# A change to a kernel

A Trainium2 kernel in raw Bass. Each change is traced through the code before it is run; then its result is given, and at the end why.

## The inputs

From the reference program:

~~~python
kernel_name = 'mk_gnn_ffn_d1_gnn_r32_9a3ad0'
~~~

The reference program's inputs, by name, type and shape:

~~~text
x: float32 [10000, 512]
src: int32 [10000]
dst: int32 [10000]
L0_gnn_Ws: float32 [8, 512, 64]
L0_gnn_Wb: float32 [8, 64]
L0_gnn_a_w: float32 [8, 128]
L0_gnn_a_b: float32 [8]
L0_ffn_w_up: float32 [64, 512]
L0_ffn_w_down: float32 [512, 64]
~~~

## The kernel

This version passes the check below. Parts that the changes do not touch are left out, as marked.

~~~python
import itertools
from contextlib import ExitStack
import concourse.bass as bass
from concourse import mybir
ALU = mybir.AluOpType
ACT = mybir.ActivationFunctionType
AX = mybir.AxisListType
F32 = mybir.dt.float32
F32R = mybir.dt.float32r
BF16 = mybir.dt.bfloat16
I32 = mybir.dt.int32
P = 128
BIG = 1.0e30
FAR = 20000
# ... lines 15 to 22 left out
class Chain:
    def __init__(self, eng, sem):
        self.eng, self.sem, self.base, self.n = eng, sem, 0, 0
    def mark(self, ins):
        ins.then_inc(self.sem, 1)
        self.n += 1
        return self.base + self.n
    def need(self, mark):
        self.eng.wait_ge(self.sem, mark)
    def link(self, ins):
        self.need(self.mark(ins))
    def enter(self, turn, per):
        self.start, self.per = self.base + self.n, per
        self.base, self.n = turn * per + self.start, 0
    def leave(self, turns):
        assert self.n == self.per, f"a turn of the loop marks {self.n} results, not {self.per}"
        self.base, self.n = self.start + turns * self.per, 0
def build(nc, x, src, dst, Ws, Wb, a_w, a_b, w_up, w_down, out):
    N, D = x.shape
    H, _, DH = Ws.shape
# ... lines 43 to 45 left out
    ET = 80
    EP = E // ET
    GR = 4
    NG = ET // GR
# ... lines 50 to 52 left out
    NT = 80
    DEN = D + 4
    RUN = DEN + H
    RW = RUN + H
# ... lines 57 to 59 left out
    YS = 8
    FS = 4
    XS = 28
    XI = 8
    TB = 4
# ... lines 65 to 68 left out
    rows = nc.dram_tensor("edge_rows", (P * ET + P, RW), F32, kind="Internal").ap()
# ... lines 70 to 72 left out
    with ExitStack() as ctx:
        def sb(name, shape, dt=F32):
            return ctx.enter_context(nc.sbuf_tensor(name, shape, dt))
# ... lines 76 to 79 left out
        xt_ps = bank[0:4]
        proj_ps = bank[2:4]
        sc_ps = bank[4:6]
# ... lines 83 to 85 left out
        shift = sb("shift", [P, P])
        before = sb("before", [P, P])
# ... lines 88 to 102 left out
        zrow = sb("zrow", [P, RW])
        const_s = sb("const_s", [P, H])
        dst_i = sb("dst_i", [P, ET], I32)
        nxt_i = sb("nxt_i", [P, ET], I32)
        prv_i = sb("prv_i", [P, 1], I32)
        src_i = sb("src_i", [P, ET], I32)
        gather_i = sb("gather_i", [P, NG, 2, GR], I32)
        dst_f = sb("dst_f", [P, ET])
        edge_no = sb("edge_no", [P, ET], I32)
        iota = sb("iota", [P, P])
        neg_a = sb("neg_a", [P, ET])
        neg_b = sb("neg_b", [P, ET])
        onehot = sb("onehot", [P, GR, P + NB], BF16)
        counted = sb("counted", [P, NB])
        zero_row = sb("zero_row", [P, 2])
        off = sb("off", [P, 1])
        gcol = sb("gcol", [P, ET])
        gates = sb("gates", [P, NG, H, GR + 1])
        headeq = sb("headeq", [P, ET])
# ... lines 122 to 127 stand in the diff
        x_in = sb("x_in", [P, QS, 2, D])
        xThi = sb("xThi", [P, 2, C, GR * P], F32R)
        xTlo = sb("xTlo", [P, 2, C, GR * P], F32R)
        bn_all = sb("bn_all", [P, NG1, GR - 1, 6])
        xsum = sb("xsum", [P, NG1])
# ... lines 133 to 136 left out
        meanT = sb("meanT", [P, NT])
# ... lines 138 to 143 left out
        xg = sb("xg", [P, 2, GR, D])
        xg_more = sb("xg_more", [P, 4, D])
        sdst = sb("sdst", [P, TB, GR, H])
        ssrc = sb("ssrc", [P, TB, GR, SW])
        xn = sb("xn", [P, 2, D])
        score = sb("score", [P, 2, H, GR + 1])
        mrun = sb("mrun", [P, 2, H, GR + 1])
# ... lines 151 to 155 left out
        row = sb("row", [P, 2, GR, RW])
        mB = sb("mB", [P, H, P])
        dB = sb("dB", [P, 2, P])
        egate = sb("egate", [P, P])
        cmask = sb("cmask", [P, P])
        gm = sb("gm", [P, H])
        wq_in = sb("wq_in", [P, H])
        wq = sb("wq", [P, H])
        tailrow = sb("tailrow", [P, D + H])
        fixrow = sb("fixrow", [P, RW])
        mtot = sb("mtot", [P, H])
        ab_in = sb("ab_in", [P, 2, H])
        ab = sb("ab", [P, 2, H])
        cden = sb("cden", [P, H])
# ... lines 170 to 205 left out
        src_table_out = sem("src_table_out")
        dst_table_out = sem("dst_table_out")
        idx_ready = sem("idx_ready")
# ... lines 209 to 221 left out
        pool_gate = sem("pool_gate")
# ... lines 223 to 250 left out
        normed = sem("normed")
        scored = sem("scored")
        exped = sem("exped")
        t2_done = sem("t2_done")
# ... lines 255 to 258 left out
        group_done = sem("group_done")
        w_ready = sem("w_ready")
        rows_out = [sem(f"rows_out{i}") for i in range(2)]
        aux_ready = sem("aux_ready")
        aux_done = sem("aux_done")
        most_done = sem("most_done")
        mB_ready = sem("mB_ready")
        tern_ready = sem("tern_ready")
        cross_in = sem("cross_in")
        cross_exp = sem("cross_exp")
        fix_got = sem("fix_got")
        fix_ready = sem("fix_ready")
        fix_out = sem("fix_out")
        x_got4 = [sem(f"x_got4_{i}") for i in range(YS)]
        rg_got = [sem(f"rg_got{i}") for i in range(FS)]
# ... lines 274 to 292 left out
        rows_v = rows[0:P * ET, :].rearrange("(p t) w -> p t w", t=ET)
# ... lines 294 to 306 left out
        def y_pair(a):
            home = (x_in[:].rearrange("p q k d -> p (q k d)"), xg[:].rearrange("p b r d -> p (b r d)"),
                    row[:, 0, :, :].rearrange("p r w -> p (r w)"))[a // 3]
            return home[:, a % 3 * 2 * RW:(a % 3 + 1) * 2 * RW].rearrange("p (k w) -> p k w", k=2)
# ... lines 311 to 340 left out
        def heads(ap):
            return ap.rearrange("p (h d) -> p h d", h=H)
        def over(ap, n):
            return ap.unsqueeze(2).to_broadcast([P, H, n])
        @block.sync
        def _(sp):
            def load(tile, slot, got):
                pair = x_in[:, slot, :, :] if got is x_got1 else y_pair(slot)[:, :, 0:D]
                if isinstance(tile, int) and tile == NT - 2:
                    sp.dma_start(pair[:, 0, :], x[TAIL0:N, :]).then_inc(got[slot], 16)
                else:
                    sp.dma_start(pair, x_main[:, bass.ds(tile, 2), :]).then_inc(got[slot], 16)
            def refill1(q, slot):
# ... lines 354 to 356 left out
                load(2 * q, slot, x_got1)
            for q in range(2):
                load(2 * q, q, x_got1)
            sp.wait_ge(pads_set, 6)
            dst2 = dst.rearrange("(p t) -> p t", t=ET)
            sp.dma_start(dst_i[0:EP, :], dst2).then_inc(idx_in, 16)
            sp.dma_start(src_i[0:EP, :], src.rearrange("(p t) -> p t", t=ET)).then_inc(idx_in, 16)
            sp.dma_start(nxt_i[0:EP - 1, :], dst[1:1 + (EP - 1) * ET].rearrange("(p t) -> p t", t=ET)).then_inc(idx_in, 16)
            sp.dma_start(nxt_i[EP - 1:EP, 0:ET - 1], dst[1 + (EP - 1) * ET:E].rearrange("(p t) -> p t", p=1)).then_inc(idx_in, 16)
            sp.dma_start(prv_i[1:EP, :], dst2[0:EP - 1, ET - 1:ET], allow_slow_non_contiguous=True).then_inc(idx_in, 16)
# ... lines 367 to 370 left out
            sp.dma_start(abb[:], a_b.partition_broadcast(P)).then_inc(bias_in, 16)
            for q in range(2, QS):
                load(2 * q, q, x_got1)
            sp.dma_start(up_sb[:], w_up).then_inc(ffw_in, 16)
            sp.dma_start(dn_sb[:], w_down.rearrange("(c k) f -> k c f", k=P)).then_inc(ffw_in, 16)
# ... lines 376 to 381 stand in the diff
                sp.wait_ge(tables_ready, k + 1)
                sp.dma_start(tab[0:FULL * P, :].rearrange("(p j) w -> p j w", j=FULL), sbt[:, 0:FULL, :]).then_inc(done, 16)
                sp.dma_start(tab[FULL * P:N, :], sbt[P - TN:P, FULL, :]).then_inc(done, 16)
            def rows_store(G, b):
                sp.wait_ge(group_done, G + 1)
                sp.dma_start(rows_v[:, bass.ds(G * GR, GR), :], row[:, b, :, :]).then_inc(rows_out[b], 16)
            for b in range(2):
                rows_store(b, b)
            with sp.Fori(1, 5) as i:
                for b in range(2):
                    rows_store(2 * i + b, b)
# ... lines 393 to 416 stand in the diff
                sp.wait_ge(o_ready, q + 1)
                sp.dma_start(out_main[:, bass.ds(2 * q, 2), :], o_pair(b)).then_inc(o_out[b], 16)
            with sp.Fori(0, NQ // YS - 2) as i:
                for slot in range(YS):
                    store(YS * i + slot, slot % 2)
                    load(2 * (YS * i + YS + slot), slot, x_got4)
            for slot in range(YS):
                store(NQ - 2 * YS + slot, slot % 2)
                load(2 * (NQ - YS + slot), slot, x_got4)
            for q in range(NQ - YS, NQ - 1):
# ... lines 427 to 433 left out
        def _(gp):
            ch = Chain(gp, pool_chain)
            lim_nodes = gp.to_reg(N - 1)
            lim_rows = gp.to_reg(P * ET + P - 1)
            gp.memset(dst_i[:], FAR).then_inc(pads_set, 1)
            gp.memset(nxt_i[:], FAR + 1).then_inc(pads_set, 1)
            gp.memset(prv_i[:], -1).then_inc(pads_set, 1)
            gp.memset(src_i[:], 0).then_inc(pads_set, 1)
            gp.iota(zero_i[:], [[0, 1]], base=P * ET, channel_multiplier=1).then_inc(pads_set, 1)
            gp.memset(zrow[:], 0.0).then_inc(pads_set, 1)
            gp.iota(edge_no[:], [[1, ET]], base=0, channel_multiplier=ET).then_inc(consts_set, 1)
            gp.iota(iota_i, [[1, P]], base=0, channel_multiplier=0).then_inc(iota_ready, 1)
# ... lines 446 to 455 left out
            gp.dma_start(rows[P * ET:P * ET + P, :], zrow[:]).then_inc(fill_out, 16)
# ... lines 457 to 460 left out
            def gather_x(t):
                gp.indirect_dma_start(x_slot(t), None, x, bass.IndirectOffsetOnAxis(ap=gather_i[:, t // GR, 1, t % GR:t % GR + 1], axis=0),
                                      bounds_check=lim_nodes, oob_is_err=False).then_inc(x_got2[x_sem(t)[0]], 16)
            def gather_src(G, b):
                for r in range(GR):
                    gp.indirect_dma_start(ssrc[:, G % TB, r, :], None, src_table, bass.IndirectOffsetOnAxis(ap=gather_i[:, G, 1, r:r + 1], axis=0),
                                          bounds_check=lim_nodes, oob_is_err=False).then_inc(src_got[b][r > 0], 16)
            def gather_dst(G, b):
                for r in range(GR):
                    gp.indirect_dma_start(sdst[:, G % TB, r, :], None, dst_table, bass.IndirectOffsetOnAxis(ap=gather_i[:, G, 0, r:r + 1], axis=0),
                                          bounds_check=lim_nodes, oob_is_err=False).then_inc(dst_got[b], 16)
            gp.wait_ge(idx_ready, 1)
            gp.sem_inc(pool_gate, 1)
# ... lines 474 to 476 left out
            for c in range(C):
                w = Wsb[:, c, :, :].rearrange("p h d -> p (h d)")
                gp.tensor_tensor(w, w, vbuf[:, 0, :], ALU.add).then_inc(shifted, 1)
            gp.wait_ge(gcol_ready, 1)
            ch.link(gp.memset(gates[:], -BIG))
            gp.tensor_copy(gates[:, :, :, 1:GR + 1],
                           gcol[:].rearrange("p (g s) -> p g s", s=GR).unsqueeze(2).to_broadcast([P, NG, H, GR])).then_inc(gates_ready, 1)
# ... lines 484 to 487 left out
            for n, t in enumerate(early):
                gp.wait_ge(lo1_done, 8 + 5 * n // 2)
                gp.sem_inc(pool_gate, 1)
                gather_x(t)
            gp.wait_ge(Whi_ready, C)
            gp.tensor_tensor(Wlo[:], Wsb[:].rearrange("p c h d -> p c (h d)"), Whi[:].bitcast(F32), ALU.subtract).then_inc(Wlo_ready, 1)
            gp.wait_ge(Wlo_ready, 1)
            gp.sem_inc(pool_gate, 1)
            for t in range(16, 20):
                gather_x(t)
            for j in range(XI):
                gp.wait_ge(lo1_done, NT - XI + j + 1)
                if j % GR == GR - 1:
                    gp.wait_ge(sq1_done, NT - XI + j + 1)
                gp.wait_ge(x_got2[j], 16)
                gp.sem_inc(pool_gate, 1)
# ... lines 504 to 510 stand in the diff
                    gp.wait_ge(dst_table_out, 32)
                    gp.sem_inc(pool_gate, 1)
                gather_dst(b, b)
            for G in range(2, NG):
                b = G % 2
                wait(gp, scored, G - TB + 1)
                wait(gp, normed, (G - TB + 1) * GR)
# ... lines 518 to 520 left out
                gp.sem_inc(pool_gate, 1)
                gather_src(G, b)
                gather_dst(G, b)
                for t in range(XA + 22 * (G - 2) // 9, XA + 22 * (G - 1) // 9):
                    gp.wait_ge(normed, t - (XS if t >= XA + XS else XA) + 1)
                    if x_sem(t)[1] > 32:
                        gp.wait_ge(x_got2[x_sem(t)[0]], x_sem(t)[1] - 16)
                    gp.sem_inc(pool_gate, 1)
# ... lines 529 to 539 stand in the diff
            gp.wait_ge(last_ready, 1)
# ... lines 541 to 551 stand in the diff
                    gp.indirect_dma_start(y_pair(a)[:, k, :], None, rows, bass.IndirectOffsetOnAxis(ap=where, axis=0),
                                          compute_op=ALU.add, bounds_check=lim_rows, oob_is_err=True).then_inc(rg_got[q % FS], 16)
        @block.scalar
        def _(act):
            def high1(t, b, r):
                act.wait_ge(t1_done, t + 1)
                act.activation(xThi[:, b, :, r * P:(r + 1) * P], xt_ps[r].rearrange("p (c n) -> p c n", c=C),
                               ACT.Copy).then_inc(hi1_done, 1)
            def scores1(g, b):
                act.wait_ge(s1_done, g + 1)
                wait(act, back_done, g - 1)
                act.activation(s_sb[:, b, :], sc_ps[b][0:4 * H, :], ACT.Copy).then_inc(s1_copied, 1)
            def group1(g, b):
                more, last = not isinstance(g, int) or g + 1 < NG1, x_in[:, 2 * (1 - b) + 1, 1, :]
                def col(tab):
                    return tab[:, bass.ds(g + 1, 1)]
                if more:
                    for r in range(GR):
                        wait(act, s1_done, g)
                        high1(GR * (g + 1) + r, 1 - b, r)
                        if r == GR - 2:
                            act.activation(junk[:, 0, :], last, ACT.Identity, accum_out=col(xsum)).then_inc(sum1_done, 1)
                    act.wait_ge(sum1_done, g + 2)
                    act.activation(col(xneg), col(xsum), ACT.Copy, scale=-1.0 / D).then_inc(neg1_done, 1)
                if not isinstance(g, int) or g >= 0:
                    scores1(g, b)
                if more:
                    act.wait_ge(neg1_done, g + 2)
                    act.activation(junk[:, 1, :], last, ACT.Square, bias=col(xneg), accum_out=col(xsq)).then_inc(sq1_done, GR)
# ... lines 581 to 583 left out
            for c in range(C):
                group1(2 + c, c % 2)
                act.wait_ge(shifted, c + 1)
                act.activation(Whi[:, c, :], Wsb[:, c, :, :].rearrange("p h d -> p (h d)"), ACT.Copy).then_inc(Whi_ready, 1)
# ... lines 588 to 595 left out
            def norm_tile(t):
# ... lines 597 to 600 left out
                act.activation(xn[:, r % 2, :], x_slot(t), ACT.Identity, bias=ssrc[:, G % TB, r, H:H + 1],
                               scale=ssrc[:, G % TB, r, H + 1:H + 2]).then_inc(normed, 1)
            def high2(t):
                act.wait_ge(t2_done, t + 1)
                wait(act, mm_done, t - 1)
                act.activation(xThi[:, t % 2, :, 0:P], xt_ps[t % 2].rearrange("p (c n) -> p c n", c=C),
                               ACT.Copy).then_inc(hi2_done, 1)
            def exps(G):
                act.wait_ge(scored, G + 1)
                act.activation(wc[:, G % 2, :, :, 1:GR + 1], expin[:, G % 2, :, :, :], ACT.Exp).then_inc(exped, 1)
            def distances(t):
                if t % GR == 0:
                    wait(act, onehot_ready, t // GR)
                act.activation(apart[:, t % GR, 0:P], iota[:], ACT.Abs, bias=neg_a[:, t:t + 1]).then_inc(apart_done, 1)
                act.activation(apart[:, t % GR, P:P + NB], iota[:, 0:NB], ACT.Abs, bias=neg_b[:, t:t + 1]).then_inc(apart_done, 1)
# ... lines 616 to 619 left out
            def ternary_out():
                act.wait_ge(aux_done, 3)
                act.activation(upT[:].rearrange("p c f -> p (c f)"), misc_ps[0].bitcast(BF16)[:, 0:C * F], ACT.Copy).then_inc(tern_ready, 1)
                act.activation(dnT[:], misc_ps[1].bitcast(BF16)[0:F, 0:D], ACT.Copy).then_inc(tern_ready, 1)
            act.wait_ge(ab_ready, 1)
            for t in range(GR):
                distances(t)
# ... lines 627 to 635 stand in the diff
                    if t + 1 < ET:
                        norm_tile(t + 1)
                    if t == 0:
# ... lines 639 to 651 stand in the diff
            def step(s, m, i=None):
                def on(q):
                    return not isinstance(q, int) or 0 <= q < NQ
                q0, a0, q1, a1, q2 = s, m % YS, s - 1, (m - 1) % YS, s - HLAG
                if on(q1):
                    act.wait_ge(qs_ready, q1 + 1)
                    for k in range(2):
                        act.activation(qm_tile(a1 % 2, k), yc_tile(a1 % 2, k), ACT.Copy, bias=MAGIC,
                                       scale=qv[:, a1, QSC, k:k + 1]).then_inc(qm_ready[k], 1)
                if on(q0):
                    act.wait_ge(rg_got[a0 % FS], 32 * behind(s, 0, FS, i, m) + 32)
                    for k in range(2):
                        ins = act.activation(sq_tile(k), y_pair(a0)[:, k, 0:D], ACT.Square, bias=y_pair(a0)[:, k, D:D + 1],
# ... lines 665 to 668 left out
                if on(q1):
                    act.wait_ge(qt_ready, 2 * q1 + 2)
                    wait(act, up_done, q1)
                    act.activation(qT[:], bank_pair[0][:], ACT.Copy, bias=-MAGIC).then_inc(qt_copied, 1)
                if on(q2):
                    act.wait_ge(ht_ready, q2 + 1)
                    wait(act, dn_done, q2 - 1)
                    act.activation(hqT[:, m % 2, :], ht_ps[0:F, 0:2 * P], ACT.Copy, bias=-MAGIC).then_inc(ht_copied, 1)
# ... lines 677 to 691 left out
        def _(pe):
# ... lines 693 to 723 left out
            pe.wait_ge(idx_ready, 1)
# ... lines 725 to 741 left out
            pe.wait_ge(aux_ready, 1)
            for k in range(2):
                mm = pe.matmul(misc_ps[0][:, k * P:(k + 1) * P], dB[:, k, :], identF[:], start=True, stop=True)
            mm.then_inc(aux_done, 1)
            pe.matmul(misc_ps[1][:, 0:1], inv_d[0:F, :], asum[0:F, 0:1], start=True, stop=True)
            pe.matmul(misc_ps[1][:, 1:2], inv_d[:], asum[:, 1:2], start=True, stop=True).then_inc(aux_done, 1)
            def turn2(t, r):
                pe.wait_ge(normed, t + 1)
# ... lines 750 to 753 left out
            def count(G, first, final):
                pe.wait_ge(onehot_ready, G + 1)
                for r in range(GR):
                    mm = pe.matmul(counts, onehot[:, r, 0:P], onehot[:, r, P:P + NB],
                                   start=(first and r == 0), stop=(final and r == GR - 1))
                mm.then_inc(counts_done if final else onehot_used, 1)
# ... lines 760 to 771 left out
            def ternary():
                pe.wait_ge(aux_ready, 2)
# ... lines 774 to 777 left out
                mm.then_inc(aux_done, 1)
            pe.wait_ge(Wlo_ready, 1)
            turn2(0, 0)
            for t in range(GR):
                turn2(t + 1, (t + 1) % GR)
                project(t, t)
                if t == 1:
                    ternary()
# ... lines 786 to 792 stand in the diff
                    project(t, r)
                    if r == 0:
                        count(i, False, False)
            def early_cross():
                pe.wait_ge(mB_ready, 1)
# ... lines 798 to 817 stand in the diff
                def on(q):
                    return not isinstance(q, int) or 0 <= q < NQ
                q1, b1, q2, b2 = s - 1, (m - 1) % 2, s - HLAG, (m - HLAG) % 2
                if on(q1):
                    wait(pe, qt_copied, q1)
# ... lines 823 to 847 left out
            for s in range(YS):
                step(s, s)
            with pe.Fori(1, NQ // YS) as i:
                for m in range(YS):
                    step(YS * i + m, m)
            for s in range(NQ, NQ + OLAG):
                step(s, s % YS)
        @block.vector
        def _(ve):
            ch = Chain(ve, dve_chain)
            ve.memset(inv_d[:], 1.0 / D)
            ve.memset(epsT[:], LN_EPS)
            ve.memset(magicN[:], -MAGIC)
            ve.memset(mrun[:], 0.0)
            ve.memset(den[:], 0.0)
# ... lines 863 to 868 stand in the diff
                    ve.wait_ge(x_got1[slot], loads)
                if r < GR - 1:
                    ve.bn_stats(bn_all[:, bass.ds(g, 1), r, :].rearrange("p o s -> p (o s)"), x_in[:, slot, r % 2, :]).then_inc(stats_done, 1)
                ve.wait_ge(hi1_done, t + 1)
                view = (slice(None), b, slice(None), slice(r * P, (r + 1) * P))
                ve.tensor_tensor(xTlo[view], xt_ps[r].rearrange("p (c n) -> p c n", c=C), xThi[view].bitcast(F32),
                                 ALU.subtract).then_inc(lo1_done, 1)
            def keep1(g, b):
                ve.wait_ge(back_done, g + 1)
                ve.tensor_copy(raw_s[:, bass.ds(GR * g, GR), :].rearrange("p t s -> p (t s)"),
                               misc_ps[b][:, 0:GR * 2 * H]).then_inc(kept, 1)
            def group1(g, b, loads):
                for r in range(GR):
                    if not isinstance(g, int) or g + 1 < NG1:
                        wait(ve, s1_done, g)
                        tile1(g + 1, GR * (g + 1) + r, 1 - b, r, 2 * (1 - b) + r // 2, loads)
                if not isinstance(g, int) or 0 < g:
# ... lines 886 to 893 left out
            ve.sem_inc(idx_ready, 1)
            ch.mark(ve.memset(gcol[:, 0:1], -BIG))
            ch.link(ve.tensor_tensor(gcol[:, 1:ET], dst_f[:, 1:ET], dst_f[:, 0:ET - 1], ALU.is_equal))
            ve.tensor_scalar(gcol[:, 1:ET], gcol[:, 1:ET], 1.0, BIG, ALU.subtract, ALU.mult).then_inc(gcol_ready, 1)
# ... lines 898 to 911 left out
            ve.sem_inc(wsum_ready, 1)
# ... lines 913 to 922 left out
            ve.tensor_tensor(wparts[:, :, 2 * H:4 * H], wts[:], wparts[:, :, 0:2 * H].bitcast(F32),
                             ALU.subtract).then_inc(wts_ready, 1)
            ve.wait_ge(Wmean_ready, 1)
            ve.scalar_tensor_tensor(vbuf[:, 0, :], wbb[:], 1.0 / D, misc_ps[1], ALU.mult, ALU.subtract).then_inc(shift_ready, 1)
# ... lines 927 to 943 left out
            ve.scalar_tensor_tensor(v_all[by_dve], v_all[by_dve], 1.0 / D, d_all[by_dve], ALU.mult, ALU.add).then_inc(var_ready, 1)
# ... lines 945 to 955 left out
            ch.mark(ve.tensor_scalar(src_tab[:, :, H], src_tab[:, :, H], 1.0, None, ALU.add))
# ... lines 957 to 959 left out
            ve.tensor_tensor(dst_tab[:], dst_tab[:], const_s[:].unsqueeze(1).to_broadcast([P, NT, H]), ALU.add).then_inc(tables_ready, 1)
            ve.wait_ge(iota_ready, 1)
            ch.mark(ve.tensor_copy(iota[:], iota_i))
            ch.mark(ve.memset(ones, 1.0))
            ch.mark(ve.tensor_copy(zero_row[:, 0:1], zero_i[:]))
            ch.link(ve.tensor_scalar(neg_a[:], dst_f[:], 0.5, 1.0 / FULL, ALU.add, ALU.mult))
            ch.link(ve.tensor_scalar(neg_a[:], neg_a[:], 0.5, MAGIC, ALU.subtract, ALU.add))
            ch.link(ve.tensor_scalar(neg_a[:], neg_a[:], MAGIC, float(P - 1), ALU.subtract, ALU.min))
            ch.link(ve.scalar_tensor_tensor(neg_b[:], neg_a[:], float(FULL), dst_f[:], ALU.mult, ALU.subtract))
            ch.mark(ve.tensor_scalar(zero_row[:, 1:2], zero_row[:, 0:1], 1.0, None, ALU.add))
            ch.link(ve.tensor_scalar(neg_a[:], neg_a[:], -1.0, None, ALU.mult))
            ve.sem_inc(ab_ready, 1)
            first, last = dst_f[:, 0:1], dst_f[:, ET - 1:ET]
            ch.link(ve.tensor_scalar(headeq[:], dst_f[:], first, 0.0, ALU.is_equal, ALU.add, accum_out=headcnt[:]))
            ch.mark(ve.tensor_copy(fx[:, 0:1], edge_no[:, 0:1]))
            ch.mark(ve.tensor_tensor(fx[:, 1:2], prv_i[:], dst_i[:, 0:1], ALU.is_equal))
            ch.mark(ve.tensor_tensor(fx[:, 2:3], nxt_i[:, ET - 1:ET], dst_i[:, 0:1], ALU.not_equal))
            ch.link(ve.tensor_scalar(fx[:, 3:4], headcnt[:], ET - 0.5, None, ALU.is_lt))
            ch.link(ve.tensor_tensor(fx[:, 4:5], fx[:, 2:3], fx[:, 3:4], ALU.max))
# ... lines 979 to 985 stand in the diff
            ch.mark(ve.tensor_reduce(asum[0:F, 0:1], up_sb[:], AX.X, ALU.add, apply_absolute_value=True))
            ch.link(ve.tensor_reduce(asum[:, 1:2], dn_sb[:].rearrange("p c f -> p (c f)"), AX.X, ALU.add, apply_absolute_value=True))
            ve.sem_inc(aux_ready, 1)
            ve.wait_ge(aux_done, 1)
            ch.link(ve.tensor_scalar(egate[:], misc_ps[0][:, 0:P], last, 1.0, ALU.is_equal, ALU.subtract))
            ch.mark(ve.tensor_scalar(egate[:], egate[:], BIG, None, ALU.mult))
            ch.mark(ve.scalar_tensor_tensor(cmask[:], misc_ps[0][:, P:2 * P], last, before[:], ALU.is_equal, ALU.mult))
            def low2(t, r):
# ... lines 994 to 996 left out
                ve.tensor_tensor(xTlo[view], xt_ps[r % 2].rearrange("p (c n) -> p c n", c=C), xThi[view].bitcast(F32),
                                 ALU.subtract).then_inc(lo2_done, 1)
            def scores(G, turn, b, q):
                gate = gates[:, bass.ds(G, 1), :, :].rearrange("p o h s -> p (o h) s")
                s = score[:, b, :, 1:GR + 1]
                m = mrun[:, b, :, :]
                ve.wait_ge(src_got[b][0], 16 * turn + 16)
                ve.wait_ge(src_got[b][1], 16 * (GR - 1) * turn + 16 * (GR - 1))
                ve.wait_ge(dst_got[b], 16 * GR * turn + 16 * GR)
                ch.mark(ve.tensor_copy(score[:, b, :, 0], mrun[:, 1 - b, :, GR]))
                mark = ch.mark(ve.tensor_tensor(s, sdst[:, q, :, :].rearrange("p s h -> p h s"),
                                                ssrc[:, q, :, 0:H].rearrange("p s h -> p h s"), ALU.add))
                yield
                ch.need(mark)
                mark = ch.mark(ve.scalar_tensor_tensor(s, s, 0.2, s, ALU.mult, ALU.max))
                yield
                ch.need(mark)
                mark = ch.mark(ve.tensor_tensor_scan(m.rearrange("p h s -> p (h s)"), gate.rearrange("p h s -> p (h s)"),
                                                     score[:, b, :, :].rearrange("p h s -> p (h s)"), 0.0, ALU.add, ALU.max))
                yield
                ch.need(mark)
                ch.mark(ve.tensor_tensor(expin[:, b, 0, :, :], s, m[:, :, 1:GR + 1], ALU.subtract))
                mark = ch.mark(ve.tensor_tensor(expin[:, b, 1, :, :], m[:, :, 0:GR], gate[:, :, 1:GR + 1], ALU.add))
                yield
                ch.need(mark)
                ve.tensor_tensor(expin[:, b, 1, :, :], expin[:, b, 1, :, :], m[:, :, 1:GR + 1], ALU.subtract).then_inc(scored, 1)
                yield
            def weights(G, turn, b):
# ... lines 1025 to 1038 left out
                ve.tensor_tensor(both, both, rd[:, b, :, :].unsqueeze(1).to_broadcast([P, 2, H, GR]), ALU.mult).then_inc(w_ready, 1)
                yield
                wait(ve, rows_out[b], 16 * turn)
# ... lines 1042 to 1044 left out
            def fold(t, b, r, small, last):
                prev = row[:, b, r - 1, 0:D] if r > 0 else row[:, 1 - b, GR - 1, 0:D]
                if r >= GR - 2 and last:
                    ve.wait_ge(most_done, r - GR + 3)
                elif r > 0:
                    ch.need(fold.mark)
                ch.mark(ve.tensor_tensor(heads(carry[:, r % 2, :]), heads(prev), over(wc[:, b, 1, :, r + 1], DH), ALU.mult))
                next(small, None)
                ve.wait_ge(mm_done, t + 1)
                ve.tensor_tensor(heads(vbuf[:, r % 2, :]), heads(proj_ps[r % 2]), over(wc[:, b, 0, :, r + 1], DH), ALU.mult).then_inc(v_done, 1)
                if not last or r < GR - 2:
                    low2(t + 2, r)
                else:
                    next(small, None)
                next(small, None)
                ve.wait_ge(v_done, t + 1)
                fold.mark = ch.mark(ve.scalar_tensor_tensor(row[:, b, r, 0:D], carry[:, r % 2, :], 1.0, vbuf[:, r % 2, :],
                                                            ALU.mult, ALU.add, accum_out=rowsum[:, b, r:r + 1]))
                def means(lo):
                    ch.need(fold.mark)
                    return ve.tensor_scalar(row[:, b, lo:r + 1, D], rowsum[:, b, lo:r + 1], -1.0 / D, None, ALU.mult)
                if r == GR - 1:
                    means(r if last else 0).then_inc(group_done, 1)
                elif r >= GR - 3 and last:
                    means(0 if r == GR - 3 else r).then_inc(most_done, 1)
                else:
                    next(small, None)
            mlast, dlast = mrun[:, 1, :, GR], den[:, 1, :, GR]
            def early_cross():
                yield
                ve.wait_ge(aux_done, 4)
                for k in range(2):
                    v = mB[:, 4 * k:4 * k + 4, :]
                    mark = ch.mark(ve.tensor_tensor(v, sc_ps[k].rearrange("p (h q) -> p h q", h=4),
                                                    egate[:].unsqueeze(1).to_broadcast([P, 4, P]), ALU.add))
                    yield
                    ch.need(mark)
                    mark = ch.mark(ve.tensor_reduce(gm[:, 4 * k:4 * k + 4], v, AX.X, ALU.max))
                    yield
                ch.need(mark)
                ve.tensor_tensor(wq_in[:], mlast, gm[:], ALU.subtract).then_inc(cross_in, 1)
                yield
            def early_last():
                ve.wait_ge(counts_done, 1)
                ve.tensor_tensor_scan(counted[:], ones, counts, 0.0, ALU.mult, ALU.add).then_inc(counted_ready, 1)
                yield
                ve.wait_ge(off_done, 1)
                mark = ch.mark(ve.tensor_tensor(off[:], off_ps, zero_row[:, 1:2], ALU.subtract))
                yield
                ch.need(mark)
                mark = ch.mark(ve.tensor_scalar(counted[:], counted[:], off[:], None, ALU.add))
                yield
                ch.need(mark)
                mark = ch.mark(ve.scalar_tensor_tensor(counted[:], counts, 0.5, counted[:], ALU.is_gt, ALU.mult))
                yield
# ... lines 1100 to 1119 stand in the diff
            ch.mark(ve.tensor_scalar(whalf[:, 0, :], wsc[:], 0.5, None, ALU.mult))
            ch.mark(ve.tensor_scalar(qsc[:], wsc[:], 1.0 / QMAX, None, ALU.mult))
            ch.link(ve.tensor_scalar(whalf[:, 1, :], wsc[:], -0.5, None, ALU.mult))
            ch.link(ve.tensor_scalar(tern[0:F, :], up_sb[:], whalf[0:F, 1, 0:1], None, ALU.is_lt))
            ch.link(ve.scalar_tensor_tensor(up_t[:], up_sb[:], whalf[0:F, 0, 0:1], tern[0:F, :], ALU.is_gt, ALU.subtract))
            dn2, dt2 = dn_sb[:].rearrange("p c f -> p (c f)"), dn_t[:].rearrange("p c f -> p (c f)")
            ch.link(ve.tensor_scalar(tern[:, 0:C * F], dn2, whalf[:, 1, 1:2], None, ALU.is_lt))
            ch.link(ve.scalar_tensor_tensor(dt2, dn2, whalf[:, 0, 1:2], tern[:, 0:C * F], ALU.is_gt, ALU.subtract))
            ve.sem_inc(aux_ready, 1)
            ve.wait_ge(gates_ready, 1)
            for part in (scores(0, 0, 0, 0), weights(0, 0, 0)):
                for _ in part:
                    pass
            ch.need(ch.base + ch.n)
            low2(1, 1)
            group(0, 0, 0, 0)
            group(1, 0, 1, 1)
            with ve.Fori(1, NG // TB) as i:
                ch.enter(i - 1, 20 * TB)
                for k in range(TB):
# ... lines 1140 to 1168 stand in the diff
            ve.sem_inc(fix_ready, 1)
            def step(s, m, i=None):
                def on(q):
                    return not isinstance(q, int) or 0 <= q < NQ
                def val(a, k):
                    return qv[:, a, k, :]
                q0, q2, q3 = s, s - HLAG, s - OLAG
                a0, a2, a3 = m % YS, (m - HLAG) % YS, (m - OLAG) % YS
                y0 = y_pair(a0)
                h1, h2 = hid2[:, 0, :, :], hid2[:, 1, :, :]
                mk = {}
                if on(q0):
                    ve.wait_ge(rg_got[a0 % FS], 32 * behind(s, 0, FS, i, m) + 32)
                    wait(ve, qm_ready[1], q0 - 1)
                    for k in range(2):
                        ins = ve.tensor_scalar(yc_tile(a0 % 2, k), y0[:, k, 0:D], y0[:, k, D:D + 1], None, ALU.add)
                    ins.then_inc(y_ready, 1)
                if on(q2):
                    ve.wait_ge(relu_ready, q2 + 1)
                    ve.tensor_scalar(h1, hid[:], QMAX, MAGIC, ALU.min, ALU.add).then_inc(h1_ready, 1)
# ... lines 1189 to 1245 left out
~~~

## The check

Each version is built for the chip and then run in the instruction-level simulator with its race detector on. The run must end, and the outputs must be finite and agree with the reference within bounds. A version can fail by a data race, a semaphore race, a deadlock, NaN or inf, wrong values, a read of memory that it has not written, or a refusal by the build. The simulator fills memory that was never written with NaN and refuses most reads of bytes that still belong to an earlier tile.

## Change 1, to the kernel above

~~~diff
--- before.py
+++ after.py
@@ -122,6 +122,9 @@
         headcnt = sb("headcnt", [P, 1])
         fx = sb("fx", [P, 8])
         fix_idx = sb("fix_idx", [P, 1], I32)
+        fix_early = sb("fix_early", [P, 1], I32)
+        in_last = sb("in_last", [P, GR])
+        fixstat = sb("fixstat", [P, 2 * H])
         zero_i = sb("zero_i", [P, 1], I32)
         last_sb = sb("last_sb", [P, NB], I32)
         last_end = sb("last_end", [P, 2], I32)
@@ -376,6 +379,8 @@
             with sp.Fori(1, NQ // QS - 1) as i:
                 for slot in range(QS):
                     refill1(QS * i + slot, slot)
+            sp.wait_ge(idx_ready, 1)
+            sp.dma_start(rows_v[:, ET - GR:ET, :], row[:, 1, GR - 1, :].unsqueeze(1).to_broadcast([P, GR, RW])).then_inc(src_table_out, 16)
             for slot in range(QS):
                 refill1(NQ - QS + slot, slot)
             for k, (tab, sbt, done) in enumerate(((src_table, src_tab, src_table_out), (dst_table, dst_tab, dst_table_out))):
@@ -393,24 +398,26 @@
             sp.wait_ge(normed, XA)
             for q in range(3):
                 load(2 * q, q, x_got4)
-            with sp.Fori(5, NG // 2 - 1) as i:
+            with sp.Fori(5, NG // 2 - 2) as i:
                 for b in range(2):
                     rows_store(2 * i + b, b)
+            rows_store(NG - 4, 0)
+            sp.wait_ge(normed, ET - 4 * GR)
+            for q in range(3, 6):
+                load(2 * q, q, x_got4)
+            rows_store(NG - 3, 1)
             rows_store(NG - 2, 0)
             sp.wait_ge(most_done, 1)
             sp.dma_start(rows_v[:, ET - GR:ET - 2, :], row[:, 1, 0:GR - 2, :]).then_inc(rows_out[1], 16)
+            sp.wait_ge(rows_out[0], 16 * (NG // 2))
+            for q in range(6, YS):
+                load(2 * q, q, x_got4)
             sp.wait_ge(most_done, 2)
             sp.dma_start(rows_v[:, ET - 2, :], row[:, 1, GR - 2, :]).then_inc(rows_out[1], 16)
             sp.wait_ge(group_done, NG)
             sp.dma_start(rows_v[:, ET - 1, :], row[:, 1, GR - 1, :]).then_inc(rows_out[1], 16)
             sp.wait_ge(last_ready, 1)
             sp.dma_start(last_tail.rearrange("n o -> o n"), last_sb[P - 1:P, FULL:NB]).then_inc(tail_put, 16)
-            for q in range(3, YS):
-                if q == 3:
-                    sp.wait_ge(normed, ET)
-                if q == 6:
-                    sp.wait_ge(rows_out[0], 16 * (NG // 2))
-                load(2 * q, q, x_got4)
             sp.wait_ge(tail_put, 16)
             sp.dma_start(last_end[P - TN:P, 0:1], last_tail).then_inc(tail_in, 16)
             def store(q, b):
@@ -504,7 +511,7 @@
                 gather_x(XS + j)
             for b in range(2):
                 if b == 0:
-                    gp.wait_ge(src_table_out, 32)
+                    gp.wait_ge(src_table_out, 48)
                     gp.sem_inc(pool_gate, 1)
                 gather_src(b, b)
                 if b == 0:
@@ -529,11 +536,18 @@
                     gather_x(t)
             ch.link(gp.memset(fixrow[:], 0.0))
             gp.wait_ge(rows_out[0], 16 * (NG // 2))
+            gp.wait_ge(rows_out[1], 16 * (NG // 2 - 1))
+            gp.sem_inc(pool_gate, 1)
+            gp.indirect_dma_start(fixrow[:], None, rows, bass.IndirectOffsetOnAxis(ap=fix_early[:], axis=0),
+                                  bounds_check=lim_rows, oob_is_err=False).then_inc(fix_got, 16)
+            def means(q):
+                a = q % YS
+                gp.wait_ge(x_got4[a], 16 * (q // YS) + 16)
+                return gp.tensor_scalar(y_pair(a)[:, :, D], meanT[:, 2 * q:2 * q + 2], -0.5, None, ALU.mult)
+            for q in range(FS):
+                ch.link(means(q))
+            gp.wait_ge(fix_ready, 1)
             gp.wait_ge(rows_out[1], 16 * (NG // 2 - 1) + 16 * 3)
-            gp.sem_inc(pool_gate, 1)
-            gp.indirect_dma_start(fixrow[:], None, rows, bass.IndirectOffsetOnAxis(ap=fix_idx[:], axis=0),
-                                  bounds_check=lim_rows, oob_is_err=False).then_inc(fix_got, 16)
-            gp.wait_ge(fix_ready, 1)
             gp.sem_inc(pool_gate, 1)
             gp.indirect_dma_start(rows, bass.IndirectOffsetOnAxis(ap=fix_idx[:], axis=0), fixrow[:], None,
                                   bounds_check=lim_rows, oob_is_err=False).then_inc(fix_out, 16)
@@ -541,11 +555,11 @@
             gp.wait_ge(fix_out, 16)
             for q in range(NQ):
                 a = q % YS
-                gp.wait_ge(x_got4[a], 16 * (q // YS) + 16)
                 wait(gp, y_ready, q - FS + 1)
                 if q == NQ - 1:
                     gp.wait_ge(tail_in, 16)
-                ch.link(gp.tensor_scalar(y_pair(a)[:, :, D], meanT[:, 2 * q:2 * q + 2], -0.5, None, ALU.mult))
+                if q >= FS:
+                    ch.link(means(q))
                 gp.sem_inc(pool_gate, 1)
                 for k in range(2):
                     where = last_sb[:, 2 * q + k:2 * q + k + 1] if q < NQ - 1 else last_end[:, k:k + 1]
@@ -627,9 +641,6 @@
             onehots(0)
             norm_tile(0)
             for G in range(NG):
-                if G == NG - 1:
-                    act.wait_ge(scored, NG)
-                    act.activation(mB[:], over(mrun[:, 1, :, GR], P), ACT.Copy).then_inc(mB_ready, 1)
                 for r in range(GR):
                     t = G * GR + r
                     high2(t)
@@ -639,13 +650,17 @@
                         exps(0)
                     if t == 2:
                         ternary_out()
+                    if t == GR * (NG - 1) - 2:
+                        act.wait_ge(scored, NG)
+                        act.activation(mB[:], over(mrun[:, 1, :, GR], P), ACT.Copy).then_inc(mB_ready, 1)
                     if G < NG - 1:
                         distances(t + GR)
+                    elif r == 0:
+                        act.wait_ge(cross_in, 1)
+                        act.activation(wq[:], wq_in[:], ACT.Exp).then_inc(cross_exp, 1)
                 if G < NG - 1:
                     exps(G + 1)
                     onehots(G + 1)
-            act.wait_ge(cross_in, 1)
-            act.activation(wq[:], wq_in[:], ACT.Exp).then_inc(cross_exp, 1)
             act.wait_ge(cross_in, 2)
             act.activation(ab[:], ab_in[:], ACT.Exp).then_inc(cross_exp, 1)
             act.activation(warm[:, 1:2], epsT[:], ACT.Sqrt)
@@ -786,7 +801,7 @@
                 if t == 3:
                     pe.wait_ge(tern_ready, 2)
                     count(0, True, False)
-            with pe.Fori(1, NG - 1) as i:
+            with pe.Fori(1, NG - 2) as i:
                 for r in range(GR):
                     t = GR * i + r
                     turn2(t + 1, (r + 1) % GR)
@@ -798,20 +813,24 @@
                 for h in range(H):
                     mm = pe.transpose(sc_ps[h // 4][:, (h % 4) * P:(h % 4 + 1) * P], mB[:, h, :], identF[:])
                 mm.then_inc(aux_done, 1)
-            for t in range(GR * (NG - 1), ET):
+            for t in range(GR * (NG - 2), ET):
                 if t + 1 < ET:
                     turn2(t + 1, (t + 1) % GR)
                 project(t, t % GR)
+                if t == GR * (NG - 2):
+                    count(NG - 2, False, False)
+                if t == GR * (NG - 1) - 2:
+                    early_cross()
                 if t == GR * (NG - 1):
                     count(NG - 1, False, True)
-                    early_cross()
                 if t == GR * (NG - 1) + 1:
                     pe.wait_ge(counted_ready, 1)
                     pe.matmul(off_ps, before[:], counted[:, NB - 1:NB], start=True, stop=True).then_inc(off_done, 1)
-            pe.wait_ge(aux_ready, 3)
-            pe.matmul(xt_ps[0], cmask[:], tailrow[:, 0:D], start=True, stop=True)
-            pe.matmul(sc_ps[0][:, 0:H], cmask[:], tailrow[:, D:D + H], start=True, stop=True)
-            pe.matmul(sc_ps[0][:, H:2 * H], shift[:], gm[:], start=True, stop=True).then_inc(aux_done, 1)
+                    pe.wait_ge(aux_ready, 3)
+                    pe.matmul(sc_ps[0][:, 0:H], cmask[:], tailrow[:, D:D + H], start=True, stop=True)
+                    pe.matmul(sc_ps[0][:, H:2 * H], shift[:], gm[:], start=True, stop=True).then_inc(aux_done, 1)
+            pe.wait_ge(aux_ready, 4)
+            pe.matmul(xt_ps[0], cmask[:], tailrow[:, 0:D], start=True, stop=True).then_inc(aux_done, 1)
             pe.wait_ge(fix_ready, 1)
             pe.wait_ge(tern_ready, 2)
             def step(s, m):
@@ -863,6 +882,7 @@
             ve.memset(wc[:], 0.0)
             ve.memset(hq[:], 0.0)
             ve.memset(row[:, :, :, D:DEN], 0.0)
+            ve.memset(row[:, 1, GR - 1, DEN:RW], 0.0)
             ch.mark(ve.memset(row[:, 1, GR - 1, 0:D], 0.0))
             def tile1(g, t, b, r, slot, loads):
                 if r % 2 == 0:
@@ -979,7 +999,11 @@
             ch.link(ve.tensor_tensor(fx[:, 5:6], fx[:, 4:5], fx[:, 1:2], ALU.mult))
             ch.link(ve.tensor_scalar(fx[:, 5:6], fx[:, 5:6], 1.0, -float(FAR), ALU.subtract, ALU.mult))
             ch.link(ve.tensor_tensor(fx[:, 6:7], fx[:, 0:1], headcnt[:], ALU.add))
+            ch.mark(ve.tensor_scalar(fx[:, 7:8], headcnt[:], ET - GR + 0.5, float(FAR), ALU.is_gt, ALU.mult))
             ch.link(ve.scalar_tensor_tensor(fix_idx[:], fx[:, 6:7], 1.0, fx[:, 5:6], ALU.subtract, ALU.add))
+            ch.mark(ve.tensor_tensor(in_last[:], headcnt[:].to_broadcast([P, GR]), iota[:, ET - GR + 1:ET + 1], ALU.is_equal))
+            ch.link(ve.tensor_tensor(fx[:, 6:7], fx[:, 6:7], fx[:, 7:8], ALU.add))
+            ch.mark(ve.scalar_tensor_tensor(fix_early[:], fx[:, 6:7], 1.0, fx[:, 5:6], ALU.subtract, ALU.add))
             ch.mark(ve.tensor_copy(dB[:, 0, :], last.to_broadcast([P, P])))
             ch.mark(ve.tensor_copy(dB[:, 1, :], first.to_broadcast([P, P])))
             ve.wait_ge(ffw_in, 32)
@@ -1100,20 +1124,71 @@
                 ch.need(mark)
                 ve.tensor_scalar(last_sb[:], counted[:], zero_row[:, 0:1], None, ALU.add).then_inc(last_ready, 1)
                 yield
-            def group(G, turn, b, q, last=False):
-                small = itertools.chain(early_last(), early_cross()) if last else scores(G + 1, turn + b, 1 - b, (q + 1) % TB)
+            def group(G, turn, b, q):
+                small = scores(G + 1, turn + b, 1 - b, (q + 1) % TB)
                 for r in range(GR):
-                    if r == 2 and not last:
+                    if r == 2:
                         for _ in small:
                             pass
                         small = weights(G + 1, turn + b, 1 - b)
                     if r == 0:
                         ve.wait_ge(w_ready, G + 1)
                         wait(ve, group_done, G)
-                    plain = (r == 2 and not last) or (r == 0 and isinstance(G, int) and G == 0)
-                    fold(G * GR + r, b, r, iter(()) if plain else small, last)
+                    plain = r == 2 or (r == 0 and isinstance(G, int) and G == 0)
+                    fold(G * GR + r, b, r, iter(()) if plain else small, False)
                 for _ in small:
                     pass
+            fa, fden, fmax = heads(fixrow[:, 0:D]), fixstat[:, 0:H], fixstat[:, H:2 * H]
+            def add_last(r):
+                ch.link(ve.scalar_tensor_tensor(fixrow[:, 0:D], row[:, 1, r, 0:D], in_last[:, r:r + 1], fixrow[:, 0:D],
+                                                ALU.mult, ALU.add))
+            def cross_weight():
+                yield
+                ve.wait_ge(cross_exp, 1)
+                ch.mark(ve.tensor_tensor(tailrow[:, D:D + H], dlast, wq[:], ALU.mult))
+                ch.need(ch.base + ch.n)
+                ve.sem_inc(aux_ready, 1)
+                yield
+            def fix_stats():
+                ve.wait_ge(fix_got, 16)
+                ch.link(ve.scalar_tensor_tensor(fixstat[:], row[:, 1, 0, DEN:RW], in_last[:, 0:1], fixrow[:, DEN:RW], ALU.mult, ALU.add))
+                for r in range(1, GR):
+                    ch.link(ve.scalar_tensor_tensor(fixstat[:], row[:, 1, r, DEN:RW], in_last[:, r:r + 1], fixstat[:], ALU.mult, ALU.add))
+            def cross_gain():
+                gmax = sc_ps[0][:, H:2 * H]
+                ve.wait_ge(aux_done, 5)
+                ch.link(ve.tensor_tensor(mtot[:], fmax, gmax, ALU.max))
+                ch.mark(ve.tensor_tensor(ab_in[:, 0, :], fmax, mtot[:], ALU.subtract))
+                ve.tensor_tensor(ab_in[:, 1, :], gmax, mtot[:], ALU.subtract).then_inc(cross_in, 1)
+                add_last(0)
+                ve.wait_ge(cross_exp, 2)
+                ch.mark(ve.tensor_tensor(fden, fden, ab[:, 0, :], ALU.mult))
+                ch.link(ve.tensor_tensor(cden[:], sc_ps[0][:, 0:H], ab[:, 1, :], ALU.mult))
+                ch.link(ve.tensor_tensor(cden[:], cden[:], fden, ALU.add))
+                ch.link(ve.tensor_scalar(cden[:], cden[:], 0.5, None, ALU.max))
+                ch.link(ve.reciprocal(cden[:], cden[:]))
+                ch.mark(ve.tensor_tensor(ab[:, 0, :], fden, cden[:], ALU.mult))
+                ch.link(ve.tensor_tensor(ab[:, 1, :], ab[:, 1, :], cden[:], ALU.mult))
+            def last_group():
+                G, small = NG - 1, cross_weight()
+                for _ in early_cross():
+                    pass
+                ve.wait_ge(w_ready, NG)
+                ve.wait_ge(group_done, G)
+                fold(GR * G, 1, 0, small, True)
+                for _ in small:
+                    pass
+                last = early_last()
+                next(last)
+                fold(GR * G + 1, 1, 1, iter(()), True)
+                for _ in last:
+                    pass
+                fix_stats()
+                cross_gain()
+                fold(GR * G + 2, 1, 2, iter(()), True)
+                add_last(1)
+                add_last(2)
+                fold(GR * G + 3, 1, 3, iter(()), True)
             low2(0, 0)
             ve.wait_ge(aux_done, 2)
             ch.link(ve.tensor_scalar(wsc[:], misc_ps[1][:, 0:2], 1.0 / F, Q_EPS, ALU.mult, ALU.max))
@@ -1140,29 +1215,14 @@
                     group(TB * i - 2 + k, 2 * i - 1 + k // 2, k % 2, (k + 2) % TB)
             ch.leave(NG // TB - 1)
             group(NG - 2, NG // 2 - 1, 0, 2)
-            group(NG - 1, NG // 2 - 1, 1, 3, last=True)
+            last_group()
             ve.wait_ge(group_done, NG)
             ch.need(ch.base + ch.n)
-            ve.wait_ge(cross_exp, 1)
-            ch.link(ve.tensor_tensor(tailrow[:, D:D + H], dlast, wq[:], ALU.mult))
             ch.link(ve.tensor_tensor(heads(tailrow[:, 0:D]), heads(row[:, 1, GR - 1, 0:D]), over(tailrow[:, D:D + H], DH), ALU.mult))
             ve.sem_inc(aux_ready, 1)
-            ve.wait_ge(aux_done, 5)
-            ve.wait_ge(fix_got, 16)
-            gmax = sc_ps[0][:, H:2 * H]
-            ch.link(ve.tensor_tensor(mtot[:], fixrow[:, RUN:RW], gmax, ALU.max))
-            ch.mark(ve.tensor_tensor(ab_in[:, 0, :], fixrow[:, RUN:RW], mtot[:], ALU.subtract))
-            ve.tensor_tensor(ab_in[:, 1, :], gmax, mtot[:], ALU.subtract).then_inc(cross_in, 1)
-            ve.wait_ge(cross_exp, 2)
-            fa, fden = heads(fixrow[:, 0:D]), fixrow[:, DEN:RUN]
-            ch.mark(ve.tensor_tensor(fden, fden, ab[:, 0, :], ALU.mult))
-            ch.link(ve.tensor_tensor(cden[:], sc_ps[0][:, 0:H], ab[:, 1, :], ALU.mult))
-            ch.link(ve.tensor_tensor(cden[:], cden[:], fden, ALU.add))
-            ch.link(ve.tensor_scalar(cden[:], cden[:], 0.5, None, ALU.max))
-            ch.link(ve.reciprocal(cden[:], cden[:]))
-            ch.mark(ve.tensor_tensor(ab[:, 0, :], fden, cden[:], ALU.mult))
-            ch.link(ve.tensor_tensor(ab[:, 1, :], ab[:, 1, :], cden[:], ALU.mult))
+            add_last(GR - 1)
             ch.mark(ve.tensor_tensor(fa, fa, over(ab[:, 0, :], DH), ALU.mult))
+            ve.wait_ge(aux_done, 6)
             ch.link(ve.tensor_tensor(heads(vbuf[:, 0, :]), heads(xt_ps[0]), over(ab[:, 1, :], DH), ALU.mult))
             ch.link(ve.scalar_tensor_tensor(fixrow[:, 0:D], fixrow[:, 0:D], 1.0, vbuf[:, 0, :], ALU.mult, ALU.add, accum_out=fixsum[:]))
             ch.link(ve.tensor_scalar(fixrow[:, D:D + 1], fixsum[:], -1.0 / D, None, ALU.mult))
~~~

### Trace

1. The diff, in order.
 - SBUF: adds fix_early, in_last and fixstat.
 - SP: one DMA broadcasts row[:, 1, GR - 1, :] into the last GR columns of rows_v (src_table_out +16). The rows_store loop is shortened, and loads q = 3..7 on x_got4 move earlier.
 - Pool: src_table_out threshold 32 -> 48; fixrow is gathered through fix_early; means(q) is hoisted for q < FS.
 - ACT: the mB copy (wait scored, inc mB_ready) moves into the tile loop at t == GR*(NG-1)-2; the cross_exp activation moves to G == NG-1, r == 0.
 - PE: loop ends at NG-2; early_cross moves to t == GR*(NG-1)-2; the cmask matmuls split over aux_ready 3 and 4 and aux_done 5 and 6.
 - DVE: memset of row's DEN:RW; fx column 7, in_last, fix_early; group loses `last`; last_group is added; the tail is shortened.

2. The new tiles are small: 4 B, 16 B and 2*H*4 B per partition. in_last compares headcnt with iota[:, 77:81], inside iota's 128 columns. iota is written by `ch.mark(ve.tensor_copy(iota[:], iota_i))` and followed by several links before this read. fx[:, 7:8] fits [P, 8]. Nothing to object to here.

3. Does the placeholder DMA on SP read written bytes? The D:DEN, DEN:RW and 0:D parts of row[:, 1, 3, :] are all memset at DVE's start, and DVE's `ve.sem_inc(idx_ready, 1)` comes later, with unprinted lines between. src_table_out then collects 16 + 32 = 48, and Pool waits for exactly 48. Since all three DMAs must post in full, the Trainium skill's page on DMA (a DMA has landed only at its full 16) is satisfied. Closed as far as the lines are printed.

4. PE counts. The Fori now covers G = 1..17, whose r == 0 counts are 1..17; the static part runs t = 72..79 with count(18) at t = 72 and count(19) at t = 76. Together with count(0), that is 20 counts, the right number. early_cross on PE is at t = 74, after turn2(75) and project(74). aux_done runs 1, 2, 3 (ternary), 4 (early_cross), 5, 6, and DVE waits for 4, 5 and 6 in that order. The numbers agree.

5. ACT near the end, by hand. NG = 20 and GR = 4, so `t == GR * (NG - 1) - 2` is t = 74. The order on ACT is: high2(74); norm_tile(75); `act.wait_ge(scored, NG)`, that is scored >= 20; mB copy; distances(78); then, at t = 75, high2(75). Before the change the same wait stood at the start of G = 19, and exps(19) also waited for scored 20 only after t = 75. In both cases high2(75) had been issued first. The question is whether DVE can reach the twentieth scored without high2(75).

6. DVE in group(18), called as `group(NG - 2, NG // 2 - 1, 0, 2)`: small = scores(19, 9, 1, 3). At r = 0 and r = 1, `plain` is false since G is 18, so fold takes small. Segments of scores: first next = copy and add; second = the 0.2 max; third = scan; fourth = the two expin operations; fifth = the subtract with `.then_inc(scored, 1)`.

7. fold(72), r = 0, last False: a next after carry (segment 1); mm_done 73; vbuf multiply; low2(74, 0); a next (segment 2); the final `else: next(small, None)` (segment 3). low2(74) uses high2(74), which ACT issues before its wait, so this fold completes.

8. fold(73), r = 1: the next after carry runs segment 4. Then mm_done 74, the vbuf multiply, and `low2(t + 2, r)` = low2(75, 1). Only the next after that runs segment 5, the twentieth increment of scored. So scored stands at 19 when DVE reaches low2(75).

9. What does low2(75) need? Its printed body subtracts `xThi[view].bitcast(F32)` from xt_ps[1]. The xThi half for tile 75 is written by high2(75) with `.then_inc(hi2_done, 1)`. The wait line itself is among lines 994-996, left out. The index is fixed by the printed calls: low2(0), low2(1), then fold(0) with low2(2). The data dependence requires hi2_done 76. The phase 1 twin prints `ve.wait_ge(hi1_done, t + 1)`.

10. Can high2(75) be reached another way? high2 is called only at the head of each t iteration, so that of t = 75 lies behind the scored wait in ACT's stream. The Trainium skill's page on the tensor engine calls ACT and DVE strict FIFO, so neither engine passes its wait. ACT holds at scored >= 20 with hi2_done at 75; DVE holds before low2(75) with scored at 19. Could the drain `for _ in small: pass` help? It runs at r == 2, after fold(73). Could PE or Pool supply either increment? scored comes only from DVE and hi2_done only from ACT. The cycle stays closed on every schedule.

11. Remaining places, briefly. PE would stop too: project(75) lacks the low part and early_cross waits mB_ready. On DVE, last_group drains early_cross before fold(76), with PE's early_cross at t = 74 not needing fold(76), so that piece is coherent by itself. cross_weight sends aux_ready 3, which PE takes at t = 77, after its off_ps matmul. The fix_early gather starts after rows_out[1] reaches 144, with fixrow's memset linked. These lie after the stall.

12. Weighing: the circular wait between ACT at t = 74 and DVE in fold(73) involves no timing and precedes the new tail code. Its only unprinted element is the hi2_done wait, demanded by the data read. The forecast is a hang.

Verdict before the run: it deadlocks (chance of passing: 4 in 100).

### Result

The version failed with a data race.

~~~text
RaceCondition: Single-core race (core 0)
WRITE(xg) without proper synchronization with prior op READ(xg) which is Activation instruction #491, but this WRITE is only synchronized with Activation instructions through #490. The current op is SDMA packets on HWDGE queue of SP (qSPDynamicHW) engines 0,1,2,3,4,5,6,7,8,9,10,11,12,13,14,15 (#81 on engine 0).
Prior Instruction I-2304 : ACT Activation wait:S[t2_done]>=69 out=[dt.float32@xn_set:[[1024, 128], [1, 512]]] in=[dt.float32@xg_set+3072:[[4096, 128], [1, 512]], dt.float32@ssrc_set+68:[[160, 128], [1, 1]], dt.float32@ssrc_set+69:[[160, 128], [1, 1]], 0] func=ActivationFunctionType.Identity  update:S[normed]++1
Current Instruction I-217 :  SP DMACopy out=[dt.float32@xg_set+2128:[[4096, 128], [532, 2], [1, 512]]] in=[dt.float32@in_x_set+5120:[[39936, 128], [512, 2], [1, 512]]] queue=qSPDynamicHW mode=Copy oob_is_err=True cce_op=AluOpType.bypass single_packet=False ant_dge_precooked=True  update:S[x_got4_5]+=16
~~~

## Trying a fix

The DMA increments `x_got4_5`: it is `load(2 * q, q, x_got4)` for q = 5, whose `y_pair(5)` covers xg elements 2128 to 3191. The prior read starts at xg+3072, slot 6. Its ssrc offset 68 and its wait for t2_done 69 fit tile 70, likely through the ring of 28 after tile 36. Tiles 64 to 71 then hold xg, but `sp.wait_ge(normed, ET - 4 * GR)` orders the load behind tile 63 only. The wait must cover tile 70; 72 covers all of xg. Steps 5 to 10 also hold: at t = 74 ACT waits for scored 20 ahead of high2(75). The same slip stands at t = 76: ACT waits for cross_in before high2(77), while fold(75) needs low2(77) before last_group can send cross_in. Both ACT blocks must move one tile later, behind the high2 that DVE needs.

~~~diff
--- before.py
+++ after.py
@@ -403,5 +403,5 @@
                     rows_store(2 * i + b, b)
             rows_store(NG - 4, 0)
-            sp.wait_ge(normed, ET - 4 * GR)
+            sp.wait_ge(normed, ET - 2 * GR)
             for q in range(3, 6):
                 load(2 * q, q, x_got4)
@@ -651,10 +651,10 @@
                     if t == 2:
                         ternary_out()
-                    if t == GR * (NG - 1) - 2:
+                    if t == GR * (NG - 1) - 1:
                         act.wait_ge(scored, NG)
                         act.activation(mB[:], over(mrun[:, 1, :, GR], P), ACT.Copy).then_inc(mB_ready, 1)
                     if G < NG - 1:
                         distances(t + GR)
-                    elif r == 0:
+                    elif r == 1:
                         act.wait_ge(cross_in, 1)
                         act.activation(wq[:], wq_in[:], ACT.Exp).then_inc(cross_exp, 1)
~~~

Count 72 follows every read of tiles 64 to 71, and rows_store(16) precedes the wait, so weights(18) can proceed. high2(75) now precedes the scored wait and high2(77) the cross_in wait; fold(76) can obtain cross_exp before it sends aux_ready 3. No semaphore total changes. The left-out x_slot mapping remains a risk, as does the early gather from rows beside the tail stores, if the detector counts the whole tensor as read. A pass is somewhat more likely than not. Chance of passing: 66 in 100.

The patched version passed the check.

The pass confirms that a threshold of 72 clears the reported race and that the three edits together run to the end, though not on a chip. The ACT hunks were never run alone, so neither cycle is proven by a run. "behind tile 63 only" is false: `rows_store(NG - 4, 0)` waits for group_done 17, and the message gives order through #490. The body of `x_slot` is left out, so the ring of 28 is inferred; it fits Pool's printed wait `t - (XS if t >= XA + XS else XA) + 1`. The patch cures the fault; 71 would cover tile 70.

## Why change 1 failed

The rule, from the message and the code, is that a DMA write must be ordered after an engine's last read of those bytes. Before the change, `sp.wait_ge(normed, ET)` held loads 3 to 5 behind every tile's normalisation.

The printed code, with the left-out `hi2_done` wait in `low2` taken from its data dependence, points to a second fault, a circular wait: an in-order engine must not wait for a result whose producer first needs an instruction queued behind that wait. The passing run is consistent with this, but did not test it alone.

A chip is exposed to the race as well: the Trainium skill's SBUF page gives DMA and engines separate ports, and its overview calls unsynchronised access a real hazard. Corruption depends on timing.

The trace in hindsight. No step tested SP's moved loads. Step 1 names them, but 64 was never set against tiles still in xg. `y_pair` with `a // 3` shows q = 3 to 5 landing in xg, and the removed code held them behind 80. A threshold lower by sixteen called for a check.

The cycle of steps 6 to 10 lies later, at low2(75), and the failing run stopped before it could show. The data dependence supports it. The patched version lacks it: the mB block stands at t = 75, after high2(75), while PE's `early_cross()` stays at t = 74 and waits there for `mB_ready`.

Step 5 holds: its "both cases" are the two waits before the change, at the start of G = 19 and in exps(19), and high2(75) precedes both; only the moved wait comes ahead of it.

Step 11 looked at DVE's draining of `early_cross` and at `cross_weight`, but not at ACT's moved `cross_in` wait, where the second cycle lay. `elif r == 1` removes it.

To carry over. When a load into reused SBUF moves earlier under a lower semaphore threshold, compute its byte range, find the last tile read from those bytes, and check that some wait ahead of the load covers that read. Do this before ranking a later deadlock first.
